# A change to a kernel

A Trainium2 kernel in raw Bass. Each change is traced through the code before it is run; then its result is given, and at the end why.

## The inputs

The reference program's inputs, by name, type and shape:

~~~text
x: float32 [8, 64, 64, 192]
L0_conv_w_q: float32 [192, 24]
L0_conv_w_k: float32 [192, 24]
L0_conv_w_v: float32 [192, 24]
L0_conv_w_o: float32 [24, 192]
L0_conv_gamma: float32 []
L1_conv_norm_w: float32 [192]
L1_conv_norm_b: float32 [192]
L1_conv_sel_w1: float32 [16, 4]
L1_conv_sel_b1: float32 [16]
L1_conv_sel_w2: float32 [4, 16]
L1_conv_sel_b2: float32 [4]
L1_conv_fc1_w: float32 [384, 192]
L1_conv_fc1_b: float32 [384]
L1_conv_conv_w: float32 [384, 1, 3]
L1_conv_conv_b: float32 [384]
L1_conv_fc2_w: float32 [192, 384]
L1_conv_fc2_b: float32 [192]
~~~

## The kernel

This version passes the check below. Parts that the changes do not touch are left out, as marked.

~~~python
import concourse.bass as bass
from concourse import mybir
from contextlib import ExitStack
F32 = mybir.dt.float32
F32R = mybir.dt.float32r
I32 = mybir.dt.int32
ALU = mybir.AluOpType
ACT = mybir.ActivationFunctionType
AX = mybir.AxisListType
P = 128
B, HH, WW, C = 8, 64, 64, 192
L = HH * WW
HC = C // 2
D = C // 8
DIN = 2 * C
M1 = DIN // P
CH = 512
NCH = L // CH
TC = CH // P
NT = L // P
G = 32
WARM = 4
RW = CH // WW
NQ = NT // WARM
PS_SLOTS = 8
LN_EPS = 1e-5
OW = C + 1
QT = 4
AHEAD = 5 * QT
PAIRS = NT * QT
N_STEPS = 15
N_SETUP = 7 + M1 + 2 + 2 + 1
N_DIR = 17
def conv_seq_two_layers(nc, x, wqkv, wo, gamma, nwb, nwc, nbc, nb0, sw1, sb1, sw2, sb2,
                        fc1, fc1b, cw, cb, fc2, fc2b, consts, out):
    ctx = ExitStack()
    with ctx:
        def sb(name, shape, dt=F32):
            return ctx.enter_context(nc.sbuf_tensor(name, shape, dt))
        def sem(name):
            return ctx.enter_context(nc.semaphore(name))
# ... lines 42 to 45 left out
        WQKV = sb("WQKV", [HC, 2, 3 * G])
        WO = sb("WO", [P, OW])
        gam = sb("gam", [P, 1])
        NWB = sb("NWB", [P, C])
        NWC = sb("NWC", [HC, 2])
        NBC = sb("NBC", [HC, 2])
# ... lines 52 to 54 left out
        CW = sb("CW", [P, M1, 3])
        CB = sb("CB", [P, M1])
# ... lines 57 to 62 left out
        RANK = sb("RANK", [1, 4])
        nbm = sb("nbm", [P, 1])
        XL = sb("XL", [P, 2, TC, C])
        XTC = sb("XTC", [HC, 2, 2, CH])
        QA = sb("QA", [P, L], F32R)
        KA = sb("KA", [P, L], F32R)
        VT = sb("VT", [G, 2, CH])
        V = sb("V", [P, NT, G])
        QC = sb("QC", [P, 5 * P], F32R)
        MP = sb("MP", [P, 5, QT])
        NM = sb("NM", [P, TC])
        PE_ = sb("PE_", [P, PS_SLOTS, CH])
        PVS = sb("PVS", [P, CH])
        XR = sb("XR", [P, TC, C])
        RS = sb("RS", [P, 2])
        X1 = sb("X1", [P, NT, C])
        ST = sb("ST", [P, TC, 6])
        CST = sb("CST", [P, 5, TC])
        TMP = sb("TMP", [P, 6, TC])
        nmr = sb("nmr", [P, TC])
        rstd = sb("rstd", [P, TC])
        XN = sb("XN", [P, TC, C])
        GW = sb("GW", [P, TC, C])
        GS = sb("GS", [P, NT])
        GG = sb("GG", [P, NT])
        DV = sb("DV", [P, NT])
        SA = sb("SA", [P, 2])
        XNT = sb("XNT", [HC, 2, L])
        HB = sb("HB", [P, 2, M1, CH + 2])
        T = sb("T", [P, 2, M1, CH])
        SC = sb("SC", [1, 4])
        HID = sb("HID", [1, 16])
        LG = sb("LG", [1, 4, 16])
        LO = sb("LO", [1, 4])
        MX = sb("MX", [1, 1])
        EQ = sb("EQ", [1, 4])
        DF = sb("DF", [1, 1])
        DI = sb("DI", [1, 1], I32)
        PS = ctx.enter_context(nc.psum_tensor("PS", [P, 8, CH], F32))
# ... lines 102 to 111 left out
        high_done = sem("high_done")
        low_done = sem("low_done")
        vt_done = sem("vt_done")
        v_ready = sem("v_ready")
        vzero = sem("vzero")
        parts_copied = [sem(f"parts_copied{i}") for i in range(NCH // 2)]
        q5_loaded = sem("q5_loaded")
        qt_loaded = [sem(f"qt_loaded{k}") for k in range(4)]
        s1_done = sem("s1_done")
        max_done = sem("max_done")
        nm_ready = sem("nm_ready")
        m4_moved = sem("m4_moved")
        mrow_done = sem("mrow_done")
        qm_ready = sem("qm_ready")
        s2_done = sem("s2_done")
        exp_done = sem("exp_done")
        pv_done = sem("pv_done")
        pvs_ready = sem("pvs_ready")
        xr_loaded = sem("xr_loaded")
        o_done = sem("o_done")
        rs_ready = sem("rs_ready")
        x1_ready = sem("x1_ready")
        bn_done = sem("bn_done")
        pool_step = sem("pool_step")
# ... lines 136 to 141 left out
        xnt_a = sem("xnt_a")
# ... lines 143 to 165 left out
            (CB[:, :], cb), (W2[:, :, :], fc2), (B2[:, :], fc2b), (SW1[:, :, :], sw1), (SB1[:, :], sb1),
            (SW2[:, :, :], sw2), (SB2[:, :], sb2), (RANK[:, :], consts[3, 0:1, 0:4]),
        ]
        NW = len(loads)
        def score_bank(j, t):
            return (4, 5, 0, 1)[t % 4] if isinstance(j, int) and j == NCH - 1 else 4 + t % 2
        def carry(engine):
            engine.sem_inc(carried, 1)
        @block.sync
        def _(sp):
            for dst, src in loads:
                sp.dma_start(dst, src).then_inc(wload, 16)
            def chunk_of(tensor, b, c):
                return tensor[bass.ds(b, 1), :, bass.ds(c * TC, TC), :].rearrange("a p i c -> (a p) i c")
            def load_x(n, c):
                sp.wait_ge(xt_done, n * NCH + (c + 1))
                carry(sp)
                sp.dma_start(XL[:, c % 2], chunk_of(x_t, n, c)).then_inc(xl_loaded[c % 2], 16)
            def copy_parts(n, i):
                sp.wait_ge(low_done, n * NCH + (2 * i + 4))
                carry(sp)
                cols = slice(i * 2 * CH, (i + 1) * 2 * CH)
                for dst, g, s in ((QA, 1, 0), (QA, 3, 2), (KA, 2, 0), (KA, 3, 1)):
                    sp.dma_start(dst[g * G:(g + 1) * G, cols].bitcast(F32),
                                 dst[s * G:(s + 1) * G, cols].bitcast(F32)).then_inc(parts_copied[i], 16)
            def first_tiles(n):
                sp.wait_ge(parts_copied[0], n * 64 + 64)
                sp.dma_start(QC[:, :].bitcast(F32), QA[:, 0:5 * P].bitcast(F32)).then_inc(q5_loaded, 16)
            def prepare(n):
                for c in range(2, NCH):
                    load_x(n, c)
                    if c % 2 == 0 and c >= 4:
                        copy_parts(n, c // 2 - 2)
                    if c == 5:
                        first_tiles(n)
                for i in (NCH // 2 - 2, NCH // 2 - 1):
                    copy_parts(n, i)
            def load_query(tile, k, tiles=1):
                sp.dma_start(QC[:, k * P:(k + tiles) * P].bitcast(F32),
                             QA[:, bass.ds(tile * P, tiles * P)].bitcast(F32)).then_inc(qt_loaded[k], 16)
            def first_window(b):
                sp.wait_ge(s1_done, b * PAIRS + AHEAD)
                for t in range(5, 9):
                    load_query(t, t % 4)
            def residual(b, j):
                sp.wait_ge(x1_ready, b * (2 * NCH) + j * 2 + 2)
                sp.dma_start(XR[:, :, :], chunk_of(x_t, b, j)).then_inc(xr_loaded, 16)
            def attend(b, j, tiles):
                for k in range(tiles):
                    sp.wait_ge(s1_done, b * PAIRS + j * (4 * QT) + (AHEAD + (k + 1) * QT))
                    load_query(j * 4 + (9 + k), (k + 1) % 4)
                    if k == 1:
                        residual(b, j)
                if tiles < 2:
                    residual(b, j)
            def attention(b):
                with sp.Fori(0, NCH - 3) as j:
                    attend(b, j, 4)
                attend(b, NCH - 3, 3)
                attend(b, NCH - 2, 0)
                attend(b, NCH - 1, 0)
            def store(b, c):
                sp.wait_ge(out_ready, b * NCH + c + 2)
                sp.dma_start(chunk_of(out_t, b, c), X1[:, bass.ds(c * TC, TC), :]).then_inc(stored, 16)
            load_x(0, 0)
            load_x(0, 1)
            prepare(0)
            first_window(0)
            with sp.Fori(0, B - 1) as b:
                attention(b)
                load_x(b + 1, 0)
# ... lines 237 to 244 left out
            with sp.Fori(0, NCH) as c:
                store(B - 1, c)
            sp.wait_ge(stored, 16 * NCH * B + 16)
        @block.gpsimd
        def _(pool):
# ... lines 250 to 256 left out
            def statistics(b, c):
                n = b * (NCH * N_STEPS) + c * N_STEPS
                step = [0]
                def op(*parts):
                    for out, x, y, how in parts:
                        step[0] += 1
                        pool.tensor_tensor(out, x, y, how).then_inc(pool_step, 1)
                    pool.wait_ge(pool_step, n + step[0])
                pool.wait_ge(bn_done, b * (2 * NCH) + c * 2 + 2)
                pool.wait_ge(xn_ready, b * NT + c * TC + 1)
                msum, mdiff, vsum, a, y, w = (TMP[:, k, :] for k in range(6))
                op((mdiff, ST[:, :, 1], ST[:, :, 4], ALU.subtract), (vsum, ST[:, :, 2], ST[:, :, 5], ALU.add))
# ... lines 269 to 278 left out
            def weigh(b, c):
                pool.wait_ge(xn_ready, b * NT + c * TC + (TC + 1))
                pool.wait_ge(gs_ready, b * NCH + c + 1)
                pool.tensor_tensor(GW[:, :, :], XN[:, :, :], NWB[:, :].unsqueeze(1).broadcast_to([P, TC, C]),
                                   ALU.mult).then_inc(gw_ready, 1)
                xv = X1[:, bass.ds(c * TC, TC), :]
                pool.tensor_tensor(xv, xv, B2[:, :].unsqueeze(1).broadcast_to([P, TC, C]), ALU.add).then_inc(x1b_ready, 1)
            def attention(b):
                with pool.Fori(0, NCH - 1) as c:
                    statistics(b, c)
                    weigh(b, c)
# ... lines 290 to 297 left out
        def _(act):
# ... lines 299 to 303 left out
            def copy_xt(n, c):
                act.wait_ge(xt_done, n * NCH + (c + 3))
                act.wait_ge(proj_done, n * NCH + (c + 1))
                nc.scalar.activation(XTC[:, c % 2, 0, :], PS[0:HC, 2 * (c % 2), :], ACT.Copy).then_inc(xtc_a, 1)
            def high_parts(n, c):
                act.wait_ge(proj_done, n * NCH + (c + 3))
                cols = slice(c * CH, (c + 1) * CH)
                nc.scalar.activation(VT[:, c % 2, :], PS[2 * G:3 * G, 4 + c % 2, :], ACT.Copy)
                nc.scalar.activation(QA[0:G, cols], PS[0:G, 4 + c % 2, :], ACT.Copy)
                nc.scalar.activation(KA[G:2 * G, cols], PS[G:2 * G, 4 + c % 2, :], ACT.Copy).then_inc(high_done, 1)
            def copy_sums(b, j):
                act.wait_ge(pv_done, b * (NCH * NQ) + j * NQ + (NQ + 2))
                act.wait_ge(o_done, b * (2 * NCH) + j * 2 + 2)
                nc.scalar.activation(PVS[:, :], PS[:, 6, :], ACT.Copy).then_inc(pvs_ready, 1)
            def copy_xnt(b, c, k):
                act.wait_ge(xnt_done, b * (2 * NCH) + c * 2 + (k + 3))
                nc.scalar.activation(XNT[:, k, bass.ds(c * CH, CH)], PS[0:HC, 7, :], ACT.Copy).then_inc(xnt_a, 1)
            def normalise(b, j, t):
                if t == 0:
                    act.wait_ge(rstd_ready, b * NCH + j + 2)
                    act.wait_ge(xnt_done, b * (2 * NCH) + j * 2 + 2)
                    act.wait_ge(gw_ready, b * NCH + j + 1)
                nc.scalar.activation(XN[:, t, :], X1[:, bass.ds(j * TC + t, 1), :].rearrange("p a c -> p (a c)"),
                                     ACT.Identity, bias=nmr[:, t:t + 1], scale=rstd[:, t:t + 1]).then_inc(xn_ready, 1)
            def turn(b, n):
                if b is not None:
                    copy_sums(b, NCH - 1)
                if n is not None:
                    copy_xt(n, 0)
                for c in range(NCH):
                    if n is not None:
                        if c < NCH - 1:
                            copy_xt(n, c + 1)
                        high_parts(n, c)
                    if b is not None:
                        if c == 3:
                            for t in range(TC):
                                normalise(b, NCH - 1, t)
                        if c in (4, 5):
                            copy_xnt(b, NCH - 1, c - 4)
            def maximum_row(b, j):
                act.wait_ge(mrow_done, b * NCH + j + 1)
                nc.scalar.activation(QA[0:1, bass.ds(j * CH, CH)], PS[0:1, 7, :], ACT.Copy).then_inc(qm_ready, 1)
            def attend(b, j, with_max, with_out):
                for t in range(NT):
                    if t % WARM == 0:
                        act.wait_ge(pv_done, b * (NCH * NQ) + j * NQ + (t // WARM + 1))
                    act.wait_ge(s2_done, b * (NCH * NT) + j * NT + (t + 1))
                    nc.scalar.activation(PE_[:, t % PS_SLOTS, :], PS[:, score_bank(j, t), :], ACT.Exp).then_inc(exp_done, 1)
                    if with_out:
                        if t == 3:
                            copy_sums(b, j - 1)
                        if t in range(17, 17 + TC):
                            normalise(b, j - 1, t - 17)
                        if t in (22, 26):
                            copy_xnt(b, j - 1, 0 if t == 22 else 1)
                    if with_max and t == 30:
                        maximum_row(b, j + 1)
            def attention(b):
                maximum_row(b, 0)
                attend(b, 0, True, False)
                with act.Fori(1, NCH - 1) as j:
                    attend(b, j, True, True)
                attend(b, NCH - 1, False, True)
            def hidden_chunk(b, c, s):
                act.wait_ge(conv_done, b * NCH + c + 1)
                for m in range(M1):
                    act.wait_ge(fc1_done, b * (NCH * M1) + c * M1 + (m + 1))
                    nc.scalar.activation(HB[:, s, m, 1:CH + 1], PS[:, 3 + m, :], ACT.Identity,
                                         bias=FB1[:, m:m + 1]).then_inc(h_ready, 1)
            def middle_tap(b, c, s):
                act.wait_ge(fc2_done, b * (2 * NCH) + c * 2 + 2)
                act.wait_ge(h_ready, b * (NCH * M1) + c * M1 + 2 * M1)
                for m in range(M1):
                    ins = nc.scalar.activation(T[:, s, m, :], HB[:, s, m, 1:CH + 1], ACT.Identity,
                                               bias=CB[:, m:m + 1], scale=CW[:, m, 1:2])
                ins.then_inc(mid_ready, 1)
            def gelu(b, c, s):
                act.wait_ge(conv_done, b * NCH + c + 3)
                nc.scalar.activation(T[:, s], T[:, s], ACT.Gelu).then_inc(gelu_done, 1)
            def feed_forward(b):
                hidden_chunk(b, 0, 0)
                middle_tap(b, 0, 0)
                hidden_chunk(b, 1, 1)
                with act.Fori(0, NCH // 2 - 1) as i:
                    for u in range(2):
                        gelu(b, i * 2 + u, u)
                        middle_tap(b, i * 2 + (u + 1), 1 - u)
                        hidden_chunk(b, i * 2 + (u + 2), u)
                gelu(b, NCH - 2, 0)
                middle_tap(b, NCH - 1, 1)
                gelu(b, NCH - 1, 1)
# ... lines 396 to 404 left out
        def _(dve):
            dve.wait_ge(wload, 16 * NW)
            nc.vector.tensor_scalar(WO[:, 0:C], WO[:, 0:C], gam[:, 0:1], None, ALU.mult).then_inc(setup, 1)
            nc.vector.tensor_reduce(nbm[:, :], NB0[:, :], AX.X, ALU.add).then_inc(wprep, 1)
            dve.wait_ge(wprep, 1)
            nc.vector.tensor_scalar(nbm[:, :], nbm[:, :], 1.0 / C, None, ALU.mult).then_inc(setup, 1)
            dve.wait_ge(wb1, 1)
            for k in range(2):
                nc.vector.tensor_scalar(W1[:, k, :], W1[:, k, :], NWC[:, k:k + 1], None, ALU.mult).then_inc(setup, 1)
            dve.sem_inc(setup, 1)
            dve.wait_ge(setup, N_SETUP)
            def copy_xt(n, c):
                dve.wait_ge(xt_done, n * NCH + (c + 3))
                dve.wait_ge(proj_done, n * NCH + (c + 1))
                nc.vector.tensor_copy(XTC[:, c % 2, 1, :], PS[0:HC, 2 * (c % 2) + 1, :]).then_inc(xtc_v, 1)
            def low_parts(n, c):
                cols = slice(c * CH, (c + 1) * CH)
                dve.wait_ge(high_done, n * NCH + (c + 1))
                nc.vector.tensor_tensor(QA[2 * G:3 * G, cols], PS[0:G, 4 + c % 2, :], QA[0:G, cols].bitcast(F32),
                                        ALU.subtract)
                nc.vector.scalar_tensor_tensor(KA[0:G, cols], PS[G:2 * G, 4 + c % 2, :], ident[G:2 * G, G:G + 1],
                                               KA[G:2 * G, cols].bitcast(F32), ALU.add, ALU.subtract).then_inc(low_done, 1)
            def copy_v(n, c):
                dve.wait_ge(vt_done, n * NCH + (c + 1))
                nc.vector.tensor_copy(V[:, c * TC:(c + 1) * TC, 0:D],
                                      PS[:, 6, 0:TC * G].rearrange("p (t e) -> p t e", e=G)[:, :, 0:D]).then_inc(v_ready, 1)
            def take_max(b, unit, tile, quarter, bank):
                dve.wait_ge(s1_done, b * PAIRS + unit + 1)
                if isinstance(quarter, int):
                    where = MP[:, tile, quarter:quarter + 1]
                else:
                    where = MP[:, tile, bass.ds(quarter, 1)]
                nc.vector.tensor_reduce(where, PS[:, bank:bank + 2, :], AX.XY, ALU.max).then_inc(max_done, 1)
            def join_max(b, j, units):
                dve.wait_ge(max_done, b * PAIRS + units + 2)
                nc.vector.tensor_reduce(NM[:, :], MP[:, 0:TC, :], AX.X, ALU.max, negate=True).then_inc(nm_ready, 1)
            def add_layer0(b, j, h):
                n = b * (2 * NCH) + j * 2
                if h == 0:
                    dve.wait_ge(xr_loaded, b * (16 * NCH) + j * 16 + 16)
                    dve.wait_ge(stored, b * (16 * NCH) + 16)
                dve.wait_ge(o_done, n + (h + 3))
                ov = PS[:, 7, 0:2 * OW].rearrange("p (t c) -> p t c", c=OW)
                nc.vector.reciprocal(RS[:, :], ov[:, :, C]).then_inc(rs_ready, 1)
                dve.wait_ge(rs_ready, n + (h + 1))
                for t in range(2):
                    ins = nc.vector.scalar_tensor_tensor(
                        X1[:, bass.ds(j * TC + (2 * h + t), 1), :].rearrange("p a c -> p (a c)"),
                        ov[:, t, 0:C], RS[:, t:t + 1], XR[:, 2 * h + t, :], ALU.mult, ALU.add)
                ins.then_inc(x1_ready, 1)
            def token_statistics(b, j, h):
                if h == 0:
                    dve.wait_ge(rstd_ready, b * NCH + j + 1)
                dve.wait_ge(x1_ready, b * (2 * NCH) + j * 2 + (h + 3))
                carry(dve)
                for t in range(2):
                    ins = nc.vector.bn_stats(ST[:, 2 * h + t, :],
                                             X1[:, bass.ds(j * TC + (2 * h + t), 1), :].rearrange("p a c -> p (a c)"))
                ins.then_inc(bn_done, 1)
            def sum_weighted(b, j):
                dve.wait_ge(gw_ready, b * NCH + j + 2)
                nc.vector.tensor_reduce(GS[:, bass.ds(j * TC, TC)], GW[:, :, :], AX.X, ALU.add).then_inc(gs_ready, 1)
            def attend(b, j, units, with_out):
                for u in range(max(units, 1)):
                    if u < units:
                        take_max(b, j * (4 * QT) + (AHEAD + u), (u // QT + 1) % 4, u % QT, 2 * (u % 2))
                    if with_out:
                        if u == 2 or units == 0:
                            add_layer0(b, j - 1, 0)
                        if u == 3 or units == 0:
                            token_statistics(b, j - 1, 0)
                        if u == 4 or units == 0:
                            add_layer0(b, j - 1, 1)
                            token_statistics(b, j - 1, 1)
                        if u == min(14, units - 1) or units == 0:
                            sum_weighted(b, j - 1)
                    if u == 3 * QT - 1:
                        join_max(b, j + 1, j * (4 * QT) + (AHEAD + 3 * QT))
                        dve.wait_ge(nm_ready, b * NCH + j + 2)
            def attention(b):
                attend(b, 0, 4 * QT, False)
                with dve.Fori(1, NCH - 2) as j:
                    attend(b, j, 4 * QT, True)
                attend(b, NCH - 2, 3 * QT, True)
                attend(b, NCH - 1, 0, True)
            step = [0]
            def link(b, ins):
                step[0] += 1
                ins.then_inc(dir_step, 1)
                dve.wait_ge(dir_step, b * N_DIR + step[0])
            def gradient_input(b):
                dve.wait_ge(gs_ready, b * NCH + (NCH + 1))
                nc.vector.tensor_scalar(GG[:, :], GS[:, :], 1.0 / C, nbm[:, 0:1], ALU.mult, ALU.add).then_inc(g_ready, 1)
            def gradient_sums(b):
                step[0] = 0
                dve.wait_ge(diff_done, b + 1)
                link(b, nc.vector.tensor_copy(DV[:, :], PS[:, 7, NT:2 * NT]))
                link(b, nc.vector.tensor_tensor(DV[:, 0:NT - 1], PS[:, 7, NT + 1:2 * NT], DV[:, 0:NT - 1], ALU.subtract))
                link(b, nc.vector.tensor_reduce(SA[:, 0:1], PS[:, 7, 0:NT], AX.X, ALU.add, apply_absolute_value=True))
                link(b, nc.vector.tensor_reduce(SA[:, 1:2], DV[:, 0:NT - 1], AX.X, ALU.add, apply_absolute_value=True))
                dve.sem_inc(sa_ready, 1)
# ... lines 506 to 525 left out
            def turn(b, n):
                if n is not None:
                    copy_xt(n, 0)
                for c in range(NCH):
                    if n is not None:
                        if c < NCH - 1:
                            copy_xt(n, c + 1)
                        low_parts(n, c)
                        if c >= 1:
                            copy_v(n, c - 1)
                    if b is not None:
                        if c in (0, 1):
                            add_layer0(b, NCH - 1, c)
                            token_statistics(b, NCH - 1, c)
                        if c == 5:
                            sum_weighted(b, NCH - 1)
                            gradient_input(b)
                        if c == 6:
                            gradient_sums(b)
                        if c == 7:
                            choose_direction(b)
                if n is not None:
                    copy_v(n, NCH - 1)
            def halos(b, c, s):
                dve.wait_ge(h_ready, b * (NCH * M1) + c * M1 + 2 * M1)
                nc.vector.tensor_copy(HB[:, 1 - s, :, CH + 1:CH + 2], HB[:, s, :, 1:2])
                nc.vector.tensor_copy(HB[:, s, :, 0:1], HB[:, 1 - s, :, CH:CH + 1]).then_inc(halo, 1)
                dve.wait_ge(halo, b * (NCH + 1) + c + 1)
            def first_tap(b, c, s):
                dve.wait_ge(mid_ready, b * NCH + c + 1)
                for m in range(M1):
                    ins = nc.vector.scalar_tensor_tensor(T[:, s, m, :], HB[:, s, m, 0:CH], CW[:, m, 0:1], T[:, s, m, :],
                                                         ALU.mult, ALU.add)
                ins.then_inc(tap, 1)
            def last_tap(b, c, s):
                dve.wait_ge(tap, b * NCH + c + 1)
                for m in range(M1):
                    ins = nc.vector.scalar_tensor_tensor(T[:, s, m, :], HB[:, s, m, 2:CH + 2], CW[:, m, 2:3], T[:, s, m, :],
                                                         ALU.mult, ALU.add)
                ins.then_inc(conv_done, 1)
            def add_layer1(b, c):
                dve.wait_ge(x1b_ready, b * NCH + c + 1)
                for h in range(2):
                    dve.wait_ge(fc2_done, b * (2 * NCH) + c * 2 + (h + 5))
                    xv = X1[:, bass.ds(c * TC + 2 * h, 2), :]
                    ins = nc.vector.tensor_tensor(xv, PS[:, 6 + h, 0:2 * C].rearrange("p (t c) -> p t c", c=C), xv, ALU.add)
                ins.then_inc(out_ready, 1)
            def ahead(n, quarter, tiles):
                if n is not None:
                    for k in tiles:
                        take_max(n, quarter * 5 + k, k, quarter, 0)
            def end_ahead(n):
                if n is not None:
                    join_max(n, 0, AHEAD)
                    dve.wait_ge(nm_ready, n * NCH + 1)
                    nc.vector.tensor_copy(MP[:, 0, :], MP[:, 4, :]).then_inc(m4_moved, 1)
                    dve.wait_ge(m4_moved, n + 1)
            def feed_forward(b, n):
                nc.vector.memset(HB[:, 0, :, 0:1], 0.0).then_inc(halo, 1)
                ahead(n, 0, (0, 1, 2, 3, 4))
                halos(b, 1, 1)
                first_tap(b, 0, 0)
                last_tap(b, 0, 0)
                with dve.Fori(0, NCH // 2 - 1) as i:
                    for u in range(2):
                        ahead(n, i + 1, (0,) if u == 0 else (3,))
                        halos(b, i * 2 + (u + 2), u)
                        first_tap(b, i * 2 + (u + 1), 1 - u)
                        ahead(n, i + 1, (1,) if u == 0 else (4,))
                        last_tap(b, i * 2 + (u + 1), 1 - u)
                        ahead(n, i + 1, (2,) if u == 0 else ())
                        add_layer1(b, i * 2 + u)
                end_ahead(n)
                nc.vector.memset(HB[:, 1, :, CH + 1:CH + 2], 0.0).then_inc(halo, 1)
                dve.wait_ge(halo, b * (NCH + 1) + NCH + 1)
                first_tap(b, NCH - 1, 1)
                last_tap(b, NCH - 1, 1)
                add_layer1(b, NCH - 2)
                add_layer1(b, NCH - 1)
            turn(None, 0)
            for q in range(QT):
                ahead(0, q, range(5))
            end_ahead(0)
            with dve.Fori(0, B - 1) as b:
                attention(b)
                turn(b, b + 1)
                feed_forward(b, b + 1)
            attention(B - 1)
            turn(B - 1, None)
            feed_forward(B - 1, None)
        @block.tensor
        def _(pe):
# ... lines 618 to 648 left out
            def v_by_key(n, c):
                pe.wait_ge(high_done, n * NCH + (c + 1))
                pe.wait_ge(v_ready, n * NCH + (c + 1))
                for t in range(TC):
                    ins = nc.tensor.matmul(PS[:, 6, t * G:(t + 1) * G], VT[:, c % 2, t * P:(t + 1) * P],
                                           ident[0:G, 0:G], start=True, stop=True)
                ins.then_inc(vt_done, 1)
            def scores_for_max(b, unit, slot, quarter, bank, free):
                pe.wait_ge(max_done, b * PAIRS + unit + free)
                for h in range(2):
                    if isinstance(quarter, int):
                        keys = KA[:, (2 * quarter + h) * CH:(2 * quarter + h + 1) * CH]
                    else:
                        keys = KA[:, bass.ds(quarter * (2 * CH) + h * CH, CH)]
                    ins = nc.tensor.matmul(PS[:, bank + h, :], QC[:, slot * P:(slot + 1) * P], keys, start=True, stop=True)
                ins.then_inc(s1_done, 1)
            def maximum_row(b, j):
                pe.wait_ge(nm_ready, b * NCH + j + 1)
                for t in range(TC):
                    ins = nc.tensor.transpose(PS[0:1, 7, t * P:(t + 1) * P], NM[:, t:t + 1], ident[:, :])
                ins.then_inc(mrow_done, 1)
            def output_projection(b, j, h):
                if h == 0:
                    pe.wait_ge(pvs_ready, b * NCH + j + 2)
                pe.wait_ge(x1_ready, b * (2 * NCH) + j * 2 + (h + 2))
                for t in range(2):
                    ins = nc.tensor.matmul(PS[:, 7, t * OW:(t + 1) * OW], PVS[:, (2 * h + t) * P:(2 * h + t + 1) * P],
                                           WO[:, :], start=True, stop=True)
                ins.then_inc(o_done, 1)
            def transpose_xn(b, j, k):
                if k == 0:
                    pe.wait_ge(x1_ready, b * (2 * NCH) + j * 2 + 4)
                    pe.wait_ge(xn_ready, b * NT + j * TC + (TC + 1))
                else:
                    pe.wait_ge(xnt_a, b * (2 * NCH) + j * 2 + 1)
                for t in range(TC):
                    ins = nc.tensor.transpose(PS[0:HC, 7, t * P:(t + 1) * P], XN[:, t, k * HC:(k + 1) * HC], ident[:, :])
                ins.then_inc(xnt_done, 1)
            def sums_quad(b, j, q):
                pe.wait_ge(exp_done, b * (NCH * NT) + j * NT + (WARM * q + WARM + 2))
                if q == 0:
                    pe.wait_ge(pvs_ready, b * NCH + j + 1)
                for g in range(WARM):
                    t = WARM * q + g
                    ins = nc.tensor.matmul(PS[g * G:(g + 1) * G, 6, :], V[:, t, :], PE_[:, t % PS_SLOTS, :],
                                           start=(q == 0), stop=(q == NQ - 1))
                ins.then_inc(pv_done, 1)
            def attend(b, j, units, with_out):
                pe.wait_ge(qm_ready, b * NCH + j + 1)
                def maxima(u):
                    if u < units:
                        if u % QT == 0:
                            slot = (u // QT + 1) % 4
                            per = 7 if slot else 6
                            pe.wait_ge(qt_loaded[slot], b * (16 * per) + j * 16 + 16)
                        scores_for_max(b, j * (4 * QT) + (AHEAD + u), (u // QT + 1) % 4, u % QT, 2 * (u % 2), 1)
                for q in range(NQ):
                    for g in range(WARM):
                        t = WARM * q + g
                        if units or t < 2:
                            pe.wait_ge(exp_done, b * (NCH * NT) + j * NT + (t + 1))
                        elif t < 4:
                            pe.wait_ge(max_done, b * PAIRS + (PAIRS + 2))
                        else:
                            pe.wait_ge(exp_done, b * (NCH * NT) + j * NT + (t - 1))
                        nc.tensor.matmul(PS[:, score_bank(j, t), :], KA[:, t * P:(t + 1) * P], QA[:, bass.ds(j * CH, CH)],
                                         start=True, stop=True).then_inc(s2_done, 1)
                        if g == 1:
                            maxima(2 * q)
                            if with_out and q in (1, 2):
                                output_projection(b, j - 1, q - 1)
                            if with_out and q in (5, 6):
                                transpose_xn(b, j - 1, q - 5)
                            if q == NQ - 1 and units:
                                if with_out:
                                    pe.wait_ge(xnt_a, b * (2 * NCH) + j * 2)
                                maximum_row(b, j + 1)
                            maxima(2 * q + 1)
                    if q >= 1:
                        sums_quad(b, j, q - 1)
                    elif with_out:
                        sums_quad(b, j - 1, NQ - 1)
            def attention(b):
                pe.wait_ge(v_ready, b * NCH + (NCH + 1))
                maximum_row(b, 0)
                attend(b, 0, 4 * QT, False)
                with pe.Fori(1, NCH - 2) as j:
                    attend(b, j, 4 * QT, True)
                attend(b, NCH - 2, 3 * QT, True)
                attend(b, NCH - 1, 0, True)
                sums_quad(b, NCH - 1, NQ - 1)
            def turn(b, n):
                if n is not None:
                    transpose_x(n, 0)
                for c in range(NCH):
                    if n is not None:
                        if c < NCH - 1:
                            transpose_x(n, c + 1)
                        project(n, c)
                        if c >= 1:
                            v_by_key(n, c - 1)
                    if b is not None:
                        if c in (0, 1):
                            output_projection(b, NCH - 1, c)
                        if c in (4, 5):
                            transpose_xn(b, NCH - 1, c - 4)
                        if c == 6:
                            pe.wait_ge(g_ready, b + 1)
                            pe.wait_ge(xnt_a, b * (2 * NCH) + 2 * NCH)
                            nc.tensor.matmul(PS[:, 7, 0:NT], wdiff[:, :], GG[:, :], start=True, stop=True)
                            nc.tensor.matmul(PS[:, 7, NT:2 * NT], swap[:, :], GG[:, :],
                                             start=True, stop=True).then_inc(diff_done, 1)
                        if c == 7:
                            pe.wait_ge(sa_ready, b + 1)
                            nc.tensor.matmul(PS[:, 7, 0:2], mean_w[:, :], SA[:, :], start=True, stop=True).then_inc(mean_done, 1)
                if n is not None:
                    v_by_key(n, NCH - 1)
            def feed_forward(b, n):
                if n is not None:
                    pe.wait_ge(xtc_a, n * NCH + (NCH + 2))
                    pe.wait_ge(xtc_v, n * NCH + (NCH + 2))
                    pe.wait_ge(low_done, n * NCH + (NCH + 2))
                    pe.wait_ge(v_ready, n * NCH + (NCH + 1))
                pe.wait_ge(dir_ready, b * 2 + 2)
                carry(pe)
                direction = pe.value_load(DI[0:1, 0:1], min_val=0, max_val=15)
                def ahead(quarter, tiles):
                    if n is not None:
                        for k in tiles:
                            scores_for_max(n, quarter * 5 + k, k, quarter, 0, 2)
                def hidden(c):
                    def products(view, place, apart=False):
                        for m in range(M1):
                            pe.wait_ge(h_ready, b * (NCH * M1) + c * M1 + (m + 1))
                            if apart:
                                carry(pe)
                            for k in range(2):
                                ins = nc.tensor.matmul(place(m), W1[:, k, m * P:(m + 1) * P], view(k),
                                                       start=(k == 0), stop=(k == 1))
                            ins.then_inc(fc1_done, 1)
                    def bank(m):
                        return PS[:, 3 + m, :]
                    def columns(first):
                        return lambda k: XNT[:, k, :].rearrange("p (h w) -> p w h", w=WW)[:, bass.ds(first, RW), :]
                    with pe.If(direction >= 8):
                        products(lambda k: XNT[:, k, bass.ds(c * CH, CH)], bank)
                    with pe.Else():
                        with pe.If(direction >= 2):
                            products(columns(c * RW), bank)
                        with pe.Else():
                            products(columns((NCH - 1 - c) * RW),
                                     lambda m: bank(m).rearrange("p (w h) -> p w h", h=HH)[:, ::-1, :], True)
                        pe.nop()
                    pe.nop()
                def project_out(c, s, between=()):
                    pe.wait_ge(gelu_done, b * NCH + c + 1)
                    pe.wait_ge(out_ready, b * NCH + c + 1)
                    for h in range(2):
                        for t in range(2):
                            for m in range(M1):
                                ins = nc.tensor.matmul(PS[:, 6 + h, t * C:(t + 1) * C],
                                                       T[:, s, m, (2 * h + t) * P:(2 * h + t + 1) * P], W2[:, m, :],
                                                       start=(m == 0), stop=(m == M1 - 1))
                        ins.then_inc(fc2_done, 1)
                        if h < len(between):
                            ahead(*between[h])
                hidden(0)
                if n is not None:
                    for copied in parts_copied:
                        pe.wait_ge(copied, n * 64 + 64)
                    pe.wait_ge(q5_loaded, n * 16 + 16)
                ahead(0, (0, 1, 2))
                hidden(1)
                ahead(0, (3, 4))
                with pe.Fori(0, NCH // 2 - 1) as i:
                    hidden(i * 2 + 2)
                    ahead(i + 1, (0,))
                    project_out(i * 2, 0, ((i + 1, (1,)), (i + 1, (2,))))
                    hidden(i * 2 + 3)
                    ahead(i + 1, (3,))
                    project_out(i * 2 + 1, 1, ((i + 1, (4,)),))
                project_out(NCH - 2, 0)
                project_out(NCH - 1, 1)
                pe.wait_ge(out_ready, b * NCH + (NCH + 1))
                pe.wait_ge(h_ready, b * (NCH * M1) + (NCH * M1 + M1))
            turn(None, 0)
            pe.wait_ge(xtc_a, NCH + 2)
            pe.wait_ge(xtc_v, NCH + 2)
            for copied in parts_copied:
                pe.wait_ge(copied, 64)
            pe.wait_ge(q5_loaded, 16)
            for q in range(QT):
                for k in range(5):
                    scores_for_max(0, q * 5 + k, k, q, 0, 2)
            with pe.Fori(0, B - 1) as b:
                attention(b)
                turn(b, b + 1)
                feed_forward(b, b + 1)
            attention(B - 1)
            turn(B - 1, None)
            feed_forward(B - 1, None)
def kernel(**inputs):
    import numpy as np
# ... lines 852 to 854 left out
    def halves(w):
        return np.ascontiguousarray(w.reshape(2, HC, -1).transpose(1, 0, 2))
    def tiles(w):
        return np.ascontiguousarray(w.reshape(M1, P, -1).transpose(1, 0, 2))
    def rows(w):
        return np.ascontiguousarray(np.broadcast_to(w.reshape(1, -1), (P, w.size)))
# ... lines 861 to 886 left out
    for name, v in arrays.items():
        v = np.ascontiguousarray(v)
        given[f"in_{name}"] = v
        args[name] = nc.dram_tensor(f"in_{name}", v.shape, mybir.dt.from_np(v.dtype), kind="ExternalInput").ap()
    out = nc.dram_tensor("out_x", (B, L, C), F32, kind="ExternalOutput").ap()
# ... lines 892 to 895 left out
~~~

## The check

Each version is built for the chip and then run in the instruction-level simulator with its race detector on. The run must end, and the outputs must be finite and agree with the reference within bounds. A version can fail by a data race, a semaphore race, a deadlock, NaN or inf, wrong values, a read of memory that it has not written, or a refusal by the build. The simulator fills memory that was never written with NaN and refuses most reads of bytes that still belong to an earlier tile.

## Change 1, to the kernel above

~~~diff
--- before.py
+++ after.py
@@ -26,7 +26,8 @@
 LN_EPS = 1e-5
 OW = C + 1
 QT = 4
-AHEAD = 5 * QT
+FIRST = TC + 2
+AHEAD = FIRST * QT
 PAIRS = NT * QT
 N_STEPS = 15
 N_SETUP = 7 + M1 + 2 + 2 + 1
@@ -68,8 +69,8 @@
         KA = sb("KA", [P, L], F32R)
         VT = sb("VT", [G, 2, CH])
         V = sb("V", [P, NT, G])
-        QC = sb("QC", [P, 5 * P], F32R)
-        MP = sb("MP", [P, 5, QT])
+        QC = sb("QC", [P, FIRST * P], F32R)
+        MP = sb("MP", [P, FIRST, QT])
         NM = sb("NM", [P, TC])
         PE_ = sb("PE_", [P, PS_SLOTS, CH])
         PVS = sb("PVS", [P, CH])
@@ -115,12 +116,12 @@
         v_ready = sem("v_ready")
         vzero = sem("vzero")
         parts_copied = [sem(f"parts_copied{i}") for i in range(NCH // 2)]
-        q5_loaded = sem("q5_loaded")
+        first_loaded = sem("first_loaded")
         qt_loaded = [sem(f"qt_loaded{k}") for k in range(4)]
         s1_done = sem("s1_done")
         max_done = sem("max_done")
         nm_ready = sem("nm_ready")
-        m4_moved = sem("m4_moved")
+        early_moved = sem("early_moved")
         mrow_done = sem("mrow_done")
         qm_ready = sem("qm_ready")
         s2_done = sem("s2_done")
@@ -169,6 +170,8 @@
         NW = len(loads)
         def score_bank(j, t):
             return (4, 5, 0, 1)[t % 4] if isinstance(j, int) and j == NCH - 1 else 4 + t % 2
+        def ahead_bank(quarter, k):
+            return (0, 2, 0, 6, 0, 6)[k] if isinstance(quarter, int) and quarter == 0 else 0
         def carry(engine):
             engine.sem_inc(carried, 1)
         @block.sync
@@ -190,7 +193,7 @@
                                  dst[s * G:(s + 1) * G, cols].bitcast(F32)).then_inc(parts_copied[i], 16)
             def first_tiles(n):
                 sp.wait_ge(parts_copied[0], n * 64 + 64)
-                sp.dma_start(QC[:, :].bitcast(F32), QA[:, 0:5 * P].bitcast(F32)).then_inc(q5_loaded, 16)
+                sp.dma_start(QC[:, :].bitcast(F32), QA[:, 0:FIRST * P].bitcast(F32)).then_inc(first_loaded, 16)
             def prepare(n):
                 for c in range(2, NCH):
                     load_x(n, c)
@@ -205,7 +208,7 @@
                              QA[:, bass.ds(tile * P, tiles * P)].bitcast(F32)).then_inc(qt_loaded[k], 16)
             def first_window(b):
                 sp.wait_ge(s1_done, b * PAIRS + AHEAD)
-                for t in range(5, 9):
+                for t in range(FIRST, FIRST + 4):
                     load_query(t, t % 4)
             def residual(b, j):
                 sp.wait_ge(x1_ready, b * (2 * NCH) + j * 2 + 2)
@@ -213,7 +216,7 @@
             def attend(b, j, tiles):
                 for k in range(tiles):
                     sp.wait_ge(s1_done, b * PAIRS + j * (4 * QT) + (AHEAD + (k + 1) * QT))
-                    load_query(j * 4 + (9 + k), (k + 1) % 4)
+                    load_query(j * 4 + (FIRST + 4 + k), (FIRST + k) % 4)
                     if k == 1:
                         residual(b, j)
                 if tiles < 2:
@@ -221,7 +224,7 @@
             def attention(b):
                 with sp.Fori(0, NCH - 3) as j:
                     attend(b, j, 4)
-                attend(b, NCH - 3, 3)
+                attend(b, NCH - 3, 2)
                 attend(b, NCH - 2, 0)
                 attend(b, NCH - 1, 0)
             def store(b, c):
@@ -353,11 +356,11 @@
                     if with_out:
                         if t == 3:
                             copy_sums(b, j - 1)
-                        if t in range(17, 17 + TC):
-                            normalise(b, j - 1, t - 17)
-                        if t in (22, 26):
-                            copy_xnt(b, j - 1, 0 if t == 22 else 1)
-                    if with_max and t == 30:
+                        if t in (17, 19, 21, 23):
+                            normalise(b, j - 1, (t - 17) // 2)
+                        if t in (26, 30):
+                            copy_xnt(b, j - 1, 0 if t == 26 else 1)
+                    if with_max and t == 22:
                         maximum_row(b, j + 1)
             def attention(b):
                 maximum_row(b, 0)
@@ -467,7 +470,7 @@
             def attend(b, j, units, with_out):
                 for u in range(max(units, 1)):
                     if u < units:
-                        take_max(b, j * (4 * QT) + (AHEAD + u), (u // QT + 1) % 4, u % QT, 2 * (u % 2))
+                        take_max(b, j * (4 * QT) + (AHEAD + u), (u // QT + FIRST) % 4, u % QT, 2 * (u % 2))
                     if with_out:
                         if u == 2 or units == 0:
                             add_layer0(b, j - 1, 0)
@@ -475,17 +478,18 @@
                             token_statistics(b, j - 1, 0)
                         if u == 4 or units == 0:
                             add_layer0(b, j - 1, 1)
+                        if u == 5 or units == 0:
                             token_statistics(b, j - 1, 1)
                         if u == min(14, units - 1) or units == 0:
                             sum_weighted(b, j - 1)
-                    if u == 3 * QT - 1:
-                        join_max(b, j + 1, j * (4 * QT) + (AHEAD + 3 * QT))
+                    if u == 2 * QT - 1:
+                        join_max(b, j + 1, j * (4 * QT) + (AHEAD + 2 * QT))
                         dve.wait_ge(nm_ready, b * NCH + j + 2)
             def attention(b):
                 attend(b, 0, 4 * QT, False)
                 with dve.Fori(1, NCH - 2) as j:
                     attend(b, j, 4 * QT, True)
-                attend(b, NCH - 2, 3 * QT, True)
+                attend(b, NCH - 2, 2 * QT, True)
                 attend(b, NCH - 1, 0, True)
             step = [0]
             def link(b, ins):
@@ -573,27 +577,27 @@
             def ahead(n, quarter, tiles):
                 if n is not None:
                     for k in tiles:
-                        take_max(n, quarter * 5 + k, k, quarter, 0)
+                        take_max(n, quarter * FIRST + k, k, quarter, ahead_bank(quarter, k))
             def end_ahead(n):
                 if n is not None:
                     join_max(n, 0, AHEAD)
                     dve.wait_ge(nm_ready, n * NCH + 1)
-                    nc.vector.tensor_copy(MP[:, 0, :], MP[:, 4, :]).then_inc(m4_moved, 1)
-                    dve.wait_ge(m4_moved, n + 1)
+                    nc.vector.tensor_copy(MP[:, 0:FIRST - TC, :], MP[:, TC:FIRST, :]).then_inc(early_moved, 1)
+                    dve.wait_ge(early_moved, n + 1)
             def feed_forward(b, n):
                 nc.vector.memset(HB[:, 0, :, 0:1], 0.0).then_inc(halo, 1)
-                ahead(n, 0, (0, 1, 2, 3, 4))
+                ahead(n, 0, range(FIRST))
                 halos(b, 1, 1)
                 first_tap(b, 0, 0)
                 last_tap(b, 0, 0)
                 with dve.Fori(0, NCH // 2 - 1) as i:
                     for u in range(2):
-                        ahead(n, i + 1, (0,) if u == 0 else (3,))
+                        ahead(n, i + 1, (3 * u,))
                         halos(b, i * 2 + (u + 2), u)
                         first_tap(b, i * 2 + (u + 1), 1 - u)
-                        ahead(n, i + 1, (1,) if u == 0 else (4,))
+                        ahead(n, i + 1, (3 * u + 1,))
                         last_tap(b, i * 2 + (u + 1), 1 - u)
-                        ahead(n, i + 1, (2,) if u == 0 else ())
+                        ahead(n, i + 1, (3 * u + 2,))
                         add_layer1(b, i * 2 + u)
                 end_ahead(n)
                 nc.vector.memset(HB[:, 1, :, CH + 1:CH + 2], 0.0).then_inc(halo, 1)
@@ -604,7 +608,7 @@
                 add_layer1(b, NCH - 1)
             turn(None, 0)
             for q in range(QT):
-                ahead(0, q, range(5))
+                ahead(0, q, range(FIRST))
             end_ahead(0)
             with dve.Fori(0, B - 1) as b:
                 attention(b)
@@ -662,6 +666,10 @@
                         keys = KA[:, bass.ds(quarter * (2 * CH) + h * CH, CH)]
                     ins = nc.tensor.matmul(PS[:, bank + h, :], QC[:, slot * P:(slot + 1) * P], keys, start=True, stop=True)
                 ins.then_inc(s1_done, 1)
+            def scores_ahead(n, quarter, tiles):
+                for k in tiles:
+                    scores_for_max(n, quarter * FIRST + k, k, quarter, ahead_bank(quarter, k),
+                                   1 if isinstance(quarter, int) and quarter == 0 else 2)
             def maximum_row(b, j):
                 pe.wait_ge(nm_ready, b * NCH + j + 1)
                 for t in range(TC):
@@ -670,6 +678,7 @@
             def output_projection(b, j, h):
                 if h == 0:
                     pe.wait_ge(pvs_ready, b * NCH + j + 2)
+                    pe.wait_ge(xnt_a, b * (2 * NCH) + j * 2)
                 pe.wait_ge(x1_ready, b * (2 * NCH) + j * 2 + (h + 2))
                 for t in range(2):
                     ins = nc.tensor.matmul(PS[:, 7, t * OW:(t + 1) * OW], PVS[:, (2 * h + t) * P:(2 * h + t + 1) * P],
@@ -678,6 +687,10 @@
             def transpose_xn(b, j, k):
                 if k == 0:
                     pe.wait_ge(x1_ready, b * (2 * NCH) + j * 2 + 4)
+                    if isinstance(j, int):
+                        pe.wait_ge(qm_ready, b * NCH + NCH)
+                    else:
+                        pe.wait_ge(qm_ready, b * NCH + j + 3)
                     pe.wait_ge(xn_ready, b * NT + j * TC + (TC + 1))
                 else:
                     pe.wait_ge(xnt_a, b * (2 * NCH) + j * 2 + 1)
@@ -697,11 +710,10 @@
                 pe.wait_ge(qm_ready, b * NCH + j + 1)
                 def maxima(u):
                     if u < units:
+                        slot = (u // QT + FIRST) % 4
                         if u % QT == 0:
-                            slot = (u // QT + 1) % 4
-                            per = 7 if slot else 6
-                            pe.wait_ge(qt_loaded[slot], b * (16 * per) + j * 16 + 16)
-                        scores_for_max(b, j * (4 * QT) + (AHEAD + u), (u // QT + 1) % 4, u % QT, 2 * (u % 2), 1)
+                            pe.wait_ge(qt_loaded[slot], b * (16 * len(range(FIRST + u // QT, NT, 4))) + j * 16 + 16)
+                        scores_for_max(b, j * (4 * QT) + (AHEAD + u), slot, u % QT, 2 * (u % 2), 1)
                 for q in range(NQ):
                     for g in range(WARM):
                         t = WARM * q + g
@@ -717,12 +729,12 @@
                             maxima(2 * q)
                             if with_out and q in (1, 2):
                                 output_projection(b, j - 1, q - 1)
-                            if with_out and q in (5, 6):
-                                transpose_xn(b, j - 1, q - 5)
-                            if q == NQ - 1 and units:
+                            if q == 5 and units:
                                 if with_out:
-                                    pe.wait_ge(xnt_a, b * (2 * NCH) + j * 2)
+                                    pe.wait_ge(x1_ready, b * (2 * NCH) + j * 2 + 2)
                                 maximum_row(b, j + 1)
+                            if with_out and q in (6, 7):
+                                transpose_xn(b, j - 1, q - 6)
                             maxima(2 * q + 1)
                     if q >= 1:
                         sums_quad(b, j, q - 1)
@@ -734,7 +746,7 @@
                 attend(b, 0, 4 * QT, False)
                 with pe.Fori(1, NCH - 2) as j:
                     attend(b, j, 4 * QT, True)
-                attend(b, NCH - 2, 3 * QT, True)
+                attend(b, NCH - 2, 2 * QT, True)
                 attend(b, NCH - 1, 0, True)
                 sums_quad(b, NCH - 1, NQ - 1)
             def turn(b, n):
@@ -768,14 +780,16 @@
                     pe.wait_ge(xtc_a, n * NCH + (NCH + 2))
                     pe.wait_ge(xtc_v, n * NCH + (NCH + 2))
                     pe.wait_ge(low_done, n * NCH + (NCH + 2))
+                    pe.wait_ge(parts_copied[0], n * 64 + 64)
+                    pe.wait_ge(first_loaded, n * 16 + 16)
+                    scores_ahead(n, 0, (0, 1))
                     pe.wait_ge(v_ready, n * NCH + (NCH + 1))
                 pe.wait_ge(dir_ready, b * 2 + 2)
                 carry(pe)
                 direction = pe.value_load(DI[0:1, 0:1], min_val=0, max_val=15)
                 def ahead(quarter, tiles):
                     if n is not None:
-                        for k in tiles:
-                            scores_for_max(n, quarter * 5 + k, k, quarter, 0, 2)
+                        scores_ahead(n, quarter, tiles)
                 def hidden(c):
                     def products(view, place, apart=False):
                         for m in range(M1):
@@ -812,21 +826,22 @@
                         ins.then_inc(fc2_done, 1)
                         if h < len(between):
                             ahead(*between[h])
+                if n is not None:
+                    pe.wait_ge(max_done, n * PAIRS + (2 + 2))
                 hidden(0)
+                ahead(0, (2, 3))
+                hidden(1)
+                ahead(0, (4, 5))
                 if n is not None:
-                    for copied in parts_copied:
+                    for copied in parts_copied[1:]:
                         pe.wait_ge(copied, n * 64 + 64)
-                    pe.wait_ge(q5_loaded, n * 16 + 16)
-                ahead(0, (0, 1, 2))
-                hidden(1)
-                ahead(0, (3, 4))
                 with pe.Fori(0, NCH // 2 - 1) as i:
                     hidden(i * 2 + 2)
                     ahead(i + 1, (0,))
                     project_out(i * 2, 0, ((i + 1, (1,)), (i + 1, (2,))))
                     hidden(i * 2 + 3)
                     ahead(i + 1, (3,))
-                    project_out(i * 2 + 1, 1, ((i + 1, (4,)),))
+                    project_out(i * 2 + 1, 1, ((i + 1, (4,)), (i + 1, (5,))))
                 project_out(NCH - 2, 0)
                 project_out(NCH - 1, 1)
                 pe.wait_ge(out_ready, b * NCH + (NCH + 1))
@@ -834,12 +849,11 @@
             turn(None, 0)
             pe.wait_ge(xtc_a, NCH + 2)
             pe.wait_ge(xtc_v, NCH + 2)
-            for copied in parts_copied:
-                pe.wait_ge(copied, 64)
-            pe.wait_ge(q5_loaded, 16)
+            pe.wait_ge(v_ready, NCH + 1)
+            pe.wait_ge(first_loaded, 16)
             for q in range(QT):
-                for k in range(5):
-                    scores_for_max(0, q * 5 + k, k, q, 0, 2)
+                pe.wait_ge(parts_copied[q], 64)
+                scores_ahead(0, q, range(FIRST))
             with pe.Fori(0, B - 1) as b:
                 attention(b)
                 turn(b, b + 1)
~~~

### Trace

1. Hunks in order.
 - Constants: `FIRST = TC + 2` = 6, `AHEAD` = 24 (was 20).
 - `QC` is 6 tiles wide and `MP` has 6 slots. `q5_loaded` and `m4_moved` are renamed `first_loaded` and `early_moved`.
 - `ahead_bank` gives quarter 0 the PSUM banks (0,2,0,6,0,6), each used with bank+1.
 - SP: `first_tiles` loads 6 tiles, the window starts at tile 6, `attend` loads tile `j*4+10+k`, and `attend(b, NCH-3, 2)`.
 - ACT: `normalise` moves to t = 17,19,21,23, `copy_xnt` to 26 and 30, `maximum_row` to t = 22 (was 30).
 - DVE attend: slot `(u//QT+FIRST)%4`, second `token_statistics` at u=5, `join_max` at u=7 (was 11), chunk NCH-2 has 8 units.
 - DVE ahead: 6 tiles, and `MP` moves two slots.
 - PE: `scores_ahead`; new waits in `output_projection` and `transpose_xn`; `maximum_row` at q=5 (was 7), transposes at q=6,7; feed_forward and start-up are reordered.

2. Unit totals. With NT=32 and QT=4, `PAIRS` = 128. Ahead 24, chunks 0 to 5 give 6×16 = 96, chunk 6 gives 8: total 128. SP loads 6..9, then 10..29 for j=0..4, then 30 and 31. This agrees with PE.

3. Do slots and `qt_loaded` agree? Tile 6 goes to slot 2, 7 to 3, 8 to 0, 9 to 1; tile 10 goes to slot (6+0)%4=2, loaded after `s1_done` ≥ 24+4, when tile 6's four units have finished. Loads per image: slot 2 has 6,10..30 = 7, slot 3 has 7, slots 0 and 1 have 6. `len(range(FIRST + u // QT, NT, 4))` gives 7,7,6,6. Closed by that expression.

4. Is the max row joined from the right tiles? In attend(0), u=0..7 are tiles 6 and 7 in `MP` slots 2 and 3; tiles 4 and 5 were moved to 0 and 1. `join_max` waits for `AHEAD + 2*QT + 2`, all units through u=7 given the offset of 2 in `max_done`. u=8 overwrites slot 0 only after `nm_ready`. In attend(1) the join covers tiles 8..11. The QC copies of a chunk are read before `maximum_row` alters QA row 0 for it. Values hold.

5. Quarter-0 banks. Unit 1 uses banks 2,3 and `hidden` writes banks 3,4,5. `pe.wait_ge(max_done, n * PAIRS + (2 + 2))` before `hidden(0)` requires units 0 and 1 to be read. Units 3 and 5 use 6,7, after `v_ready` and `dir_ready`. `project_out(0)` writes 6,7, but PE first issues `ahead(i + 1, (0,))` with free 2, so `max_done` ≥ n·128+8, covering unit 5. Unit 4 reuses bank 0 after unit 2 by `max_done` ≥ 5 at unit 3 and 4's own wait. No conflict.

6. Does feed_forward hang? DVE takes units 0..5 before halos. PE issues 0,1, hidden(0), 2,3, hidden(1), 4,5. hidden(1) needs `h_ready` from ACT `hidden_chunk(0)`, which needs `conv_done` of earlier chunks and `fc1_done`. No dependency returns to the taps of chunk 0, so it proceeds.

7. Bank 7 in attend(j), 1≤j≤5. `output_projection(j-1)` waits for `xnt_a` ≥ 16b+2(j-1), so the copies of earlier chunks are done. `maximum_row(j+1)` waits for `x1_ready` ≥ 16b+2j+2, so `add_layer0` has read chunk j-1. `transpose_xn(j-1)` waits for `qm_ready` ≥ 8b+(j-1)+3 = 8b+j+2, the copy of that row. For integer j it waits for 8b+8, equal to the needed count at chunk 6 and already met later. The banks are ordered.

8. Progress in attend(j), middle trip j=3. At q=5, g=1, PE has issued scores t=20 and 21 and maxima(10), then waits for `nm_ready` ≥ 8b+5. DVE reaches `join_max(4)` at u=7; before it come `add_layer0` at u=2 and 4 and `token_statistics` at u=3 and 5, each fed by PE work at q=1,2. `sum_weighted` has `min(14, 15)` = 14, after the join. So `nm_ready` arrives, ACT copies at t=22, normalises at 23, and the transposes at q=6,7 follow. It runs.

9. Last trip with units: attend(b, 6), units=8. Here `u == min(14, units - 1)` is u==7, and `u == 2 * QT - 1` is also u==7. The `sum_weighted` line stands first in the loop body, so DVE executes `sum_weighted(b, 5)` before `join_max(b, 7, ...)`. Does that form a cycle?

10. Following the waits for image 0:
 - PE at q=5, g=1 (units nonzero): scores t≤21 issued, then `maximum_row(b, 7)` waits `nm_ready` ≥ 8.
 - That count needs DVE's `join_max(b, 7, ...)`, queued behind `sum_weighted(b, 5)`, which waits `gw_ready` ≥ 5+2 = 7.
 - Offset of `gw_ready`: `normalise` of chunk j waits j+1 before overwriting XN, and the sum waits j+2 to read its own GW; so 1 is the starting count, and 7 means the GW product in `weigh` of chunk 5 has finished. In the last image and chunk, 56+7+2 = 65 is 64 increments plus 1, consistent.
 - Pool's `weigh(b, 5)` waits `xn_ready` ≥ 20+5 = 25. With starting count 1 (32 increments per image, last wait 33), it needs all four `normalise` calls of chunk 5.
 - ACT makes them in attend(6) after exps t=17,19,21,23. The fourth needs exp 23, thus `s2_done` for t=22 and 23.
 - PE issues t=22 and 23 only after leaving `maximum_row` at g=1 of q=5. ACT also has `maximum_row` at t=22, which waits for `mrow_done` from that same blocked transpose.

11. Could another path break this? Tensor instructions are issued in program order behind the wait. DVE is FIFO, per the Trainium skill's TensorE page. The first three normalises raise `xn_ready` to 24 only. Nothing else increments it, and the next `gw_ready` increment lies behind that Pool wait. The old order had the same u==11 coincidence, but the normalises ended at t=20 and PE asked for the row at q=7, after t=29; there the cycle was open. Now the fourth normalise at t=23 lies beyond PE's wait after t=21. The loop closes on every schedule.

12. Start-up: `parts_copied[q]` covers key columns q·1024 to q·1024+1023, the quarter each pass reads; `first_loaded` covers QC; `v_ready` frees bank 6. No earlier failure is visible. The left-out lines, including choose_direction, project, statistics and transpose_x, do not touch the cycle.

13. Weighing: banks, slots and counts hold through chunk 5. In chunk 6 of the first image, PE waits for DVE, DVE for Pool, Pool for ACT and ACT for PE. The forecast is a hang there, certain and first.

Verdict before the run: it deadlocks (chance of passing: 3 in 100).

### Result

The version deadlocked.

~~~text
DeadlockException: Deadlock detected!
simulate(): machine quiescent with 15 timeline(s) still parked — deadlock:
  Core 0: PL waits for ACT, ACT waits for PE, PE waits for DVE, DVE waits for PL.
  The program has branches, so an instruction said to be still to come may never run.
  Core 0: PL is stuck at I-7321 (FusedRegOps, just before kernel.py:285): xn_ready (Sem142) is 24 and must be >= 25. ACT I-1169 (Activation, kernel.py:329) adds 1 on each pass of its loop, and ACT is stuck in that loop at I-1210; 23 more instructions would add to it.
  Core 0: ACT is stuck at I-1210 (Activation, kernel.py:355): s2_done (Sem131) is 214 and must be >= 215. PE I-4091 (Matmult, kernel.py:726) adds 1 on each pass of its loop, and PE is stuck in that loop at I-4959; 255 more instructions would add to it.
  Core 0: PE is stuck at I-4
~~~

## Trying a fix

Steps 9 to 11 hold the fault: xn_ready at 24 against 25 at PL, s2_done at 214 against 215 at ACT; the PE line is cut. The repair must let join_max run before sum_weighted when both fall on u = 7, keeping the early row.

~~~diff
--- before.py
+++ after.py
@@ -481,9 +481,9 @@
                         if u == 5 or units == 0:
                             token_statistics(b, j - 1, 1)
-                        if u == min(14, units - 1) or units == 0:
-                            sum_weighted(b, j - 1)
                     if u == 2 * QT - 1:
                         join_max(b, j + 1, j * (4 * QT) + (AHEAD + 2 * QT))
                         dve.wait_ge(nm_ready, b * NCH + j + 2)
+                    if with_out and (u == min(14, units - 1) or units == 0):
+                        sum_weighted(b, j - 1)
             def attention(b):
                 attend(b, 0, 4 * QT, False)
~~~

In chunk 6 nm_ready now rises after the take at u = 7, so PE transposes the row, ACT reaches the normalise after t = 23, and weigh frees the sum. No semaphore count changes, and the other chunks keep their order. The risk is a fault first reached in chunk 7, the turn or feed_forward, such as a bank 6 or 7 race around the early units; the printed waits there appear to cover it. Chance of passing: 83 in 100.

The patched version passed the check.

The pass confirms that the reordered block cures the fault in the simulator, where attention, turn and `feed_forward` now run to the end; the patched version was not run on a chip. No wait or count was added. Only `attend(b, NCH - 2)` changes order: there the weighted sum of chunk 5 now follows the join, and nothing of the change is given up. No other printed place shows the same slip. The bank 6 and 7 race that the forecast feared was not reported.

## Why change 1 failed

The rule, from the code, is that an in-order queue must not place a wait before the increment that the wait's own supplier needs. Before the change the two conditions met at u=11, but the normalises ended at t=20 and PE asked for the row after t=29, so the sum could finish first. A chip would hang too: the Trainium skill's hang page names unsatisfiable semaphore waits as a cause.

The trace in hindsight. The trace's forecast was right, and steps 9 and 10 decided it.

One slip, in step 5: "`max_done` ≥ 5 at unit 3". With free 1, unit 3 waits for n·128+4; 5 is unit 4's own wait, which alone closes the reuse of bank 0.

The failing run stopped in the first image's attention, so it tested none of what steps 5 and 6 find on `feed_forward`. The patched version ran through it, and the check reported no race and no hang there. Step 12 named the left-out lines. The cycle rests on them only for starting counts, which step 10 infers from the printed waits; the message's `xn_ready` of 24 bears that one out, and its line that DVE waits for PL agrees with the one inferred for `gw_ready`.

To carry over. When a change moves an increment later or a wait earlier on in-order queues, retrace each form of the loop body, above all a shortened last trip, where two `u ==` conditions may coincide, and check that no wait stands before the increment its supplier needs.
